# A change to a kernel

A Trainium2 kernel in raw Bass. Each change is traced through the code before it is run; then its result is given, and at the end why.

## The inputs

From the reference program:

~~~python
kernel_name = 'mk_adj_resnorm_d2_adj_r2_d04b25'
~~~

The reference program's inputs, by name, type and shape:

~~~text
x: float32 [64, 128, 384]
adj: float32 [64, 128, 128]
L0_gnn_Wq: float32 [384, 384]
L0_gnn_Wk: float32 [384, 384]
L0_gnn_Wv: float32 [384, 384]
L0_gnn_bv: float32 [384]
L0_gnn_Wo: float32 [384, 384]
L0_gnn_bo: float32 [384]
L1_gnn_wq: float32 [384, 384]
L1_gnn_bq: float32 [384]
L1_gnn_wk: float32 [384, 384]
L1_gnn_bk: float32 [384]
L1_gnn_wv: float32 [384, 384]
L1_gnn_bv: float32 [384]
L1_gnn_wo: float32 [384, 384]
L1_gnn_bo: float32 [384]
L1_gnn_w1: float32 [384, 1536]
L1_gnn_b1: float32 [1536]
L1_gnn_w2: float32 [1536, 384]
L1_gnn_b2: float32 [384]
L1_gnn_alpha1: float32 [384]
L1_gnn_gamma1: float32 [384]
L1_gnn_alpha2: float32 [384]
L1_gnn_gamma2: float32 [384]
~~~

## The kernel

This version passes the check below. Parts that the changes do not touch are left out, as marked.

~~~python
from contextlib import ExitStack
import concourse.bass as bass
from concourse import mybir
F32 = mybir.dt.float32
F32R = mybir.dt.float32r
ALU = mybir.AluOpType
ACT = mybir.ActivationFunctionType
AX = mybir.AxisListType
P = 128
D = 384
DC = D // P
G = 4
TOK = G * P
HIGH, LOW = 0, 1
# ... lines 15 to 18 left out
def at_least(eng, sem, value):
    if isinstance(value, int) and value <= 0:
        return
    eng.wait_ge(sem, value)
def at_least_apart(eng, sem, value, passed):
    if isinstance(value, int):
        at_least(eng, sem, value)
    else:
        eng.wait_ge(sem, value)
        eng.sem_inc(passed, 1)
def walk_tiles(eng, tiles, body):
    for p in range(2):
        body(p, 0, p)
    with eng.Fori(1, tiles // 2 - 1) as pair:
        for p in range(2):
            body(pair * 2 + p, pair, p)
# ... lines 35 to 41 stand in the diff
    SCALE = float(D if masked else DH) ** -0.5
    HB = 4
    NB = heads // HB
    DHP = 32 if DH == 32 else 64
    OC = heads * DHP // P
    HPC = P // DHP
    blocks = []
    for c in range(DC):
        for h in range(heads):
            r0, r1 = max(h * DH, c * P), min((h + 1) * DH, (c + 1) * P)
            if r0 < r1:
                blocks.append((c, h, r0 - c * P, r1 - r0))
    NBLK = len(blocks)
# ... lines 55 to 61 left out
    rms = alpha_in is not None
    given = xT_in is not None
    XS = 0 if given else DC
    USE = {"X": 0, "K": XS, "Q": XS + DC, "V": XS + 2 * DC}
    USES = XS + 2 * DC + G
    HIGHS = XS + 2 * DC
    XP = 2 if given else 1
    with ExitStack() as ctx:
        def sb(name, shape, dt=F32):
            return ctx.enter_context(nc.sbuf_tensor(f"{tag}_{name}", shape, dt))
        def sem(name):
            return ctx.enter_context(nc.semaphore(f"{tag}_{name}"))
        ident = sb("ident", [P, P])
        w_qkv = [sb(f"w_{n}", [P, 2, DC, D], F32R) for n in "qkv"]
        w_o = sb("w_o", [P, 2, OC, D], F32R)
        bv_b = sb("bv_b", [P, D])
        bo_b = sb("bo_b", [P, D])
        if biased:
            bq_c = sb("bq_c", [P, DC])
            bqs_c = sb("bqs_c", [P, DC])
            bk_c = sb("bk_c", [P, DC])
# ... lines 83 to 89 stand in the diff
        if given:
            xT_raw = sb("xT_raw", [P, 2, TOK])
        qT = sb("qT", [P, 2, 2, DC, TOK], F32R)
        kT = sb("kT", [P, 2, 2, DC, TOK], F32R)
        k_blk = sb("k_blk", [P, 2, 2, NBLK, P], F32R)
        v = sb("v", [P, 2, G, heads, DHP])
        scores = sb("scores", [P, heads, P])
        probs = sb("probs", [P, 2, heads, P])
        pT = sb("pT", [P, max(heads, OC * 3), P])
        oT = sb("oT", [P, 2, OC, P], F32R)
        y = sb("y", [P, 2, D])
        o_nat = sb("o_nat", [P, 2, D])
        row_max = sb("row_max", [P, 2, heads])
        neg_max = sb("neg_max", [P, 2, heads])
        row_abs = sb("row_abs", [P, 2, heads])
        row_sum = sb("row_sum", [P, 2, heads])
        inv_sum = sb("inv_sum", [P, 2, heads])
        weight = sb("weight", [P, 2, heads])
        stats = sb("stats", [P, 6])
        mean_var = sb("mean_var", [P, 2, 2])
        scalars = sb("scalars", [P, 4])
        minus_half = sb("minus_half", [P, 1])
        bank = ctx.enter_context(nc.psum_tensor(f"{tag}_bank", [P, 8, 512], F32))
        s_bank = bank[:, 0:NB, :]
        t_bank = bank[:, 3:5, :]
        j_bank = bank[:, 5:7, :]
        o_bank = bank[:, 7, :]
        w_loaded = [sem(f"w_loaded{i}") for i in range(4)]
        vectors_loaded = sem("vectors_loaded")
        bias_scaled = sem("bias_scaled")
        blk_zeroed = sem("blk_zeroed")
        zeroed = sem("zeroed")
# ... lines 122 to 128 stand in the diff
        xT_low = sem("xT_low")
        adj_loaded = [sem(f"adj_loaded{i}") for i in range(2)]
        k_blk_loaded = [sem(f"k_blk_loaded{i}") for i in range(2)]
        stored = [sem(f"stored{i}") for i in range(2)]
        j_ready = sem("j_ready")
        s_ready = sem("s_ready")
        t_ready = sem("t_ready")
        pv_ready = sem("pv_ready")
        op_ready = sem("op_ready")
        high_done = sem("high_done")
        exp_done = sem("exp_done")
        pT_ready = sem("pT_ready")
        o_high_done = sem("o_high_done")
        j_done = sem("j_done")
        s_read = sem("s_read")
        neg_max_ready = sem("neg_max_ready")
        abs_done = sem("abs_done")
        inv_ready = sem("inv_ready")
        weight_ready = sem("weight_ready")
# ... lines 148 to 151 left out
        xb_ready = sem("xb_ready")
# ... lines 153 to 159 left out
        if given:
            xT_v = xT_in.rearrange("(c p) (t n) -> t p c n", p=P, n=TOK)
        second = scores[:, :, :].rearrange("p h k -> p (h k)") if given else x_nat[:, 1, :, :].rearrange("p g d -> p (g d)")
# ... lines 163 to 166 left out
        FIRST = [("X", c) for c in range(XS)] + [(k, c) for k in "KQ" for c in range(DC)] + [("V", g) for g in range(G)]
        if given:
            EARLY = [[], [], [], []]
            BEFORE = [[("K", 0)], [("K", 2)], [("Q", 1), ("Q", 2)], [("V", 1)]]
            AFTER = [[("K", 1)], [("Q", 0)], [("V", 0)], [("V", 2), ("V", 3)]]
            EXPS = [{"start": 10, "pT": 12}] * G
        else:
            EARLY = [[("X", 0), ("X", 1)], [], [], []]
            BEFORE = [[("X", 2)], [("K", 2), ("Q", 0)], [("Q", 2), ("V", 0)], [("V", 2)]]
            AFTER = [[("K", 0), ("K", 1)], [("Q", 1)], [("V", 1)], [("V", 3)]]
            EXPS = [{("X", 1): 4, "pT": 8, ("K", 0): 12}, {"start": 5, ("K", 2): 9, "pT": 12},
                    {"start": 5, ("Q", 2): 8, "pT": 12}, {"start": 4, "pT": 12}]
        is_last = lambda t: isinstance(t, int) and t == TILES - 1
        block = ctx.enter_context(nc.Block())
        weights = [(stage[0], wk_in, w_qkv[1], 1.0), (stage[1], wq_in, w_qkv[0], SCALE),
                   (stage[2], wv_in, w_qkv[2], 1.0), (stage[3], wo_in, w_o, 1.0)]
        W_READY = {"K": 1, "Q": 2, "V": 3, "O": 4}
        vectors = [(bv_b, bv_in), (bo_b, bo_in)] + ([(alpha_b, alpha_in), (gamma_b, gamma_in)] if rms else [])
        columns = [(bq_c, bq_in), (bk_c, bk_in)] if biased else []
        n_vectors = len(vectors) + len(columns)
        n_wo = 1 if DHP == DH else heads
        @block.sync
        def _(sp):
# ... lines 190 to 192 left out
            def load_x(t, p):
                sp.dma_start(x_nat[:, p, :, :], x_v[bass.ds(t, 1)].rearrange("a p g d -> p (a g) d")).then_inc(x_loaded[p], 16)
            def stage_xT(t):
                sp.dma_start(x_nat[:, t, :, :].rearrange("p g d -> p (g d)"),
# ... lines 197 to 202 left out
            def load_adj(t, p):
                sp.dma_start(adj[:, p, :, :], adj_v[bass.ds(t, 1)].rearrange("a p g d -> p (a g) d")).then_inc(adj_loaded[p], 16)
# ... lines 205 to 212 left out
                        sp.dma_start(
                            k_blk[r:r + DH, g % 2, :, :, :].rearrange("p s (c j) k -> p (s c) j k", j=HB)[:, :, j, :].bitcast(F32),
                            kT[r:r + DH, p, :, :, g * P:(g + 1) * P].rearrange("p s c k -> p (s c) k").bitcast(F32),
                        ).then_inc(k_blk_loaded[g % 2], 16)
                else:
                    for i, (c, _, r, rows) in enumerate(blocks):
                        sp.dma_start(k_blk[r:r + rows, g % 2, :, i, :].bitcast(F32),
                                     kT[r:r + rows, p, :, c, g * P:(g + 1) * P].bitcast(F32)).then_inc(k_blk_loaded[g % 2], 16)
            def store(t, g):
                n = t * G + g
                at_least_apart(sp, fin_ready, n + 1, sp_passed)
                sp.dma_start(out_v[bass.ds(t, 1), g].rearrange("a p d -> p (a d)"), o_nat[:, g % 2, :]).then_inc(stored[g % 2], 16)
# ... lines 225 to 231 stand in the diff
                with nc.allow_non_contiguous_dma(reason="bias columns, 384 elements once"):
                    sp.dma_start(dst[:, :], src.rearrange("(c p) -> p c", p=P)).then_inc(vectors_loaded, 16)
            for dst, src in vectors:
                sp.dma_start(dst[:, :], src.rearrange("(a d) -> a d", a=1).to_broadcast([P, D])).then_inc(vectors_loaded, 16)
            load_w(2)
            load_adj(0, 0)
            if given:
                stage_xT(1)
            if DHP == DH:
                load_w(3)
            else:
                sp.wait_ge(zeroed, 2)
                for h in range(heads):
                    r = (h % HPC) * DHP
                    sp.dma_start(stage[3][r:r + DH, h // HPC, :], wo_in[h * DH:(h + 1) * DH, :]).then_inc(w_loaded[3], 16)
            sp.wait_ge(blk_zeroed, 1)
            load_k_blk(0, 0, 0)
            sp.wait_ge(blk_zeroed, 2)
            load_k_blk(0, 0, 1)
            if given:
                for i in range(2):
                    sp.wait_ge(xT_low, (i + 1) * DC)
                    load_x(i, i)
            else:
                sp.wait_ge(w_low, 2)
                load_x(1, 1)
            load_adj(1, 1)
            def tile(t, pair, p):
                if is_last(t):
                    for i in range(2):
                        sp.wait_ge(stored[i], 16 * G // 2)
                    for dst, src, loaded in ahead:
                        sp.dma_start(dst, src).then_inc(loaded, 16)
                for g in range(G):
                    if not (is_last(t) and g >= 2):
                        load_k_blk(t + (g + 2) // G, (p + (g + 2) // G) % 2, (g + 2) % G)
                    more = not (isinstance(t, int) and t >= TILES - 2)
                    if g < DC and more and given:
                        load_xT(t, p, g)
                    if g == 3 and more:
                        at_least_apart(sp, xb_ready, (t + 1) * G, sp_passed)
                        load_x(t + 2, p)
                    if g == 3 and more:
                        at_least_apart(sp, s_read, (t * G + G) * NB, sp_passed)
                        load_adj(t + 2, p)
                    if g >= 2:
                        store(t, g - 2)
                    elif not (isinstance(t, int) and t == 0):
                        store(t - 1, g + 2)
            walk_tiles(sp, TILES, tile)
            store(TILES - 1, 2)
            store(TILES - 1, 3)
            for i in range(2):
                sp.wait_ge(stored[i], 16 * B // 2)
        @block.tensor
        def _(pe):
            def free_j(u):
                at_least(pe, j_done, u - 1)
            def have_xT(t):
                if given:
                    at_least(pe, xT_low, (t + 1) * DC)
                else:
                    at_least(pe, j_done, t * USES + XS)
            def project(t, pair, p, kind, i):
                u = t * USES + USE[kind] + i
                dst = j_bank[:, (p * USES + USE[kind] + i) % 2, :]
                if kind == "X":
                    if i == 0:
                        at_least(pe, x_loaded[p], 16 * (pair + 1))
                    free_j(u)
                    for g in range(G):
                        mm = pe.transpose(dst[:, g * P:(g + 1) * P], x_nat[:, p, g, i * P:(i + 1) * P], ident[:, :])
                elif kind in "QK":
# ... lines 305 to 308 left out
                    for k, (c, a, b) in enumerate(todo):
                        mm = pe.matmul(dst, w[:, a, c, i * P:(i + 1) * P], xT[:, p % XP, b, c, :],
                                       start=k == 0, stop=k == len(todo) - 1)
                else:
# ... lines 313 to 315 left out
                    for k, (c, a, b) in enumerate(todo):
                        mm = pe.matmul(dst[:, 0:D], xT[:, p % XP, a, c, i * P:(i + 1) * P], w_qkv[2][:, b, c, :],
                                       start=k == 0, stop=k == len(todo) - 1)
                mm.then_inc(j_ready, 1)
            def score(t, p, g):
                n = t * G + g
                at_least(pe, k_blk_loaded[g % 2], 16 * (HB if DH == 32 else NBLK) * (t * 2 + g // 2 + 1))
                at_least(pe, j_done, t * USES + USE["V"])
                for b in range(NB):
                    mine = [r for r in runs if r[3] // HB == b]
                    at_least(pe, s_read, (n - 1) * NB + b + 1)
                    for k, (c, i, m, h) in enumerate(mine):
                        for a, part in enumerate(PARTS):
                            col = (h % HB) * P
                            mm = pe.matmul(s_bank[:, b, col:col + m * P], qT[:, p, part[0], c, g * P:(g + 1) * P],
                                           k_blk[:, g % 2, part[1], i:i + m, :],
                                           start=k == 0 and a == 0, stop=k == len(mine) - 1 and a == 2,
                                           skip_group_check=len(mine) > 1)
                    mm.then_inc(s_ready, 1)
# ... lines 335 to 342 left out
                    mm.then_inc(t_ready, 1)
            def attend(t, p, g):
                n = t * G + g
                at_least(pe, j_done, t * USES + USE["V"] + g + 1)
                at_least(pe, y_ready, n)
                for h in range(heads):
                    if h % HB == 0:
                        at_least(pe, pT_ready, n * NB + h // HB + 1)
                    r = (h % HPC) * DHP
                    c = h // HPC
                    mm = pe.matmul(o_bank[r:r + DHP, c * P:(c + 1) * P], v[:, p, g, h, :], pT[:, h, :],
                                   start=True, stop=True)
# ... lines 355 to 360 stand in the diff
                    mm = pe.matmul(o_bank[:, 0:D], oT[:, a, c, :], w_o[:, b, c, :],
                                   start=k == 0, stop=k == len(todo) - 1)
                mm.then_inc(op_ready, 1)
            pe.wait_ge(const_made, 2)
            for kind, i in FIRST:
# ... lines 366 to 373 stand in the diff
                    if g < G - 1:
                        score(t, p, g + 1)
                    elif not last:
                        score(t + 1, 1 - p, 0)
                    if not last:
                        for kind, i in EARLY[g]:
                            project(t + 1, pair + p, 1 - p, kind, i)
                    if g > 0:
                        output(t, g - 1)
                    elif not (isinstance(t, int) and t == 0):
                        output(t - 1, G - 1)
                    if not last:
# ... lines 386 to 393 left out
            walk_tiles(pe, TILES, tile)
            output(TILES - 1, G - 1)
        @block.scalar
        def _(act):
            def high_w(i):
                st, _, dst, scale = weights[i]
                act.wait_ge(w_loaded[i], 16 * (n_wo if i == 3 else 1))
                act.activation(dst[:, HIGH, :, :], st, ACT.Copy, scale=scale).then_inc(w_high, 1)
            def high(t, p, kind, i):
                at_least(act, j_ready, t * USES + USE[kind] + i + 1)
                src = j_bank[:, (p * USES + USE[kind] + i) % 2, :]
                if kind == "X":
                    op = act.activation(xT[:, 0, HIGH, i, :], src, ACT.Copy)
                else:
                    dst = (qT if kind == "Q" else kT)[:, p, HIGH, i, :]
                    if biased:
                        op = act.activation(dst, src, ACT.Identity, bias=(bqs_c if kind == "Q" else bk_c)[:, i:i + 1])
                    else:
                        op = act.activation(dst, src, ACT.Copy)
# ... lines 413 to 425 left out
                at_least(act, t_ready, n * NB + q + 1)
                act.activation(pT[:, q * HB:(q + 1) * HB, :].rearrange("p h k -> p (h k)"),
                               t_bank[:, (NB * g + q) % 2, :], ACT.Copy).then_inc(pT_ready, 1)
            def high_o(t, g):
                at_least(act, pv_ready, t * G + g + 1)
                act.activation(oT[:, HIGH, :, :].rearrange("p c k -> p (c k)"), o_bank[:, 0:OC * P],
                               ACT.Copy).then_inc(o_high_done, 1)
            def high_xT(pair, p, c):
                k = p * DC + c
                at_least(act, xT_loaded[k % 2], 16 * (pair * DC + k // 2 + 1))
                act.activation(xT[:, p, HIGH, c, :], xT_raw[:, k % 2, :], ACT.Copy).then_inc(xT_high, 1)
            def high_staged(i, c):
# ... lines 438 to 449 stand in the diff
                act.activation(bqs_c[:, :], bq_c[:, :], ACT.Copy, scale=SCALE).then_inc(bias_scaled, 1)
                act.wait_ge(bias_scaled, 1)
            for kind, i in FIRST:
                if kind in "KQ":
                    high(0, 0, kind, i)
                if (kind, i) == ("K", 0):
                    high_w(2)
            high_w(3)
            for c in range(DC):
                if given:
                    high_staged(1, c)
            for h in range(heads):
                exp(0, 0, h)
            def tile(t, pair, p):
                for g in range(G):
                    last = is_last(t)
                    nt, ng = (t, g + 1) if g < G - 1 else (t + 1, 0)
                    done = 0
                    def exps(mark):
                        nonlocal done
                        if not (last and g == G - 1):
                            upto = heads * EXPS[g].get(mark, 0) // 12
                            for h in range(done, upto):
                                exp(nt, ng, h)
                            done = max(done, upto)
                    def highs(uses):
                        for kind, i in uses:
                            if kind != "V" and not last:
                                high(t + 1, 1 - p, kind, i)
                            exps((kind, i))
                    if given and g > 0 and not (isinstance(t, int) and t >= TILES - 2):
# ... lines 481 to 491 left out
            walk_tiles(act, TILES, tile)
        @block.vector
        def _(dve):
# ... lines 495 to 497 left out
            def low_w(i):
                st, _, dst, scale = weights[i]
                dve.wait_ge(w_high, i + 1)
                dve.scalar_tensor_tensor(out=dst[:, LOW, :, :], in0=st, scalar=scale,
                                         in1=dst[:, HIGH, :, :].bitcast(F32), op0=ALU.mult,
                                         op1=ALU.subtract).then_inc(w_low, 1)
            def evacuate(t, p, kind, i):
                u = t * USES + USE[kind] + i
                src = j_bank[:, (p * USES + USE[kind] + i) % 2, :]
                if kind == "V":
                    at_least(dve, j_ready, u + 1)
                    op = dve.tensor_tensor(v[:, p, i, :, 0:DH], src[:, 0:D].rearrange("p (h d) -> p h d", h=heads),
                                           bv_b[:, :].rearrange("p (h d) -> p h d", h=heads), ALU.add)
                else:
                    at_least(dve, high_done, t * HIGHS + USE[kind] + i + 1)
                    if kind == "X":
                        dst, hi = xT[:, 0, LOW, i, :], xT[:, 0, HIGH, i, :]
                    else:
                        k = qT if kind == "Q" else kT
                        dst, hi = k[:, p, LOW, i, :], k[:, p, HIGH, i, :]
                    if biased and kind != "X":
                        op = dve.scalar_tensor_tensor(out=dst, in0=src, scalar=(bqs_c if kind == "Q" else bk_c)[:, i:i + 1],
                                                      in1=hi.bitcast(F32), op0=ALU.add, op1=ALU.subtract)
                    else:
                        op = dve.tensor_tensor(dst, src, hi.bitcast(F32), ALU.subtract)
                op.then_inc(j_done, 1)
            def add_adjacency(t, pair, p, g):
                n = t * G + g
                if g == 0:
                    at_least(dve, adj_loaded[p], 16 * (pair + 1))
                at_least(dve, exp_done, n * NB)
                if masked:
                    at_least(dve, abs_done, n)
                for h in range(heads):
                    if h % HB == 0:
                        at_least_apart(dve, s_ready, n * NB + h // HB + 1, dve_passed)
                    op = dve.tensor_tensor_reduce(out=scores[:, h, :], in0=s_bank[:, h // HB, (h % HB) * P:(h % HB + 1) * P],
                                                  in1=adj[:, p, g, :], scale=1.0, scalar=LOWEST, op0=ALU.add,
                                                  op1=ALU.max, accum_out=row_max[:, g % 2, h:h + 1])
                    if h % HB == HB - 1:
                        op.then_inc(s_read, 1)
                    if h % HB == HB - 1:
                        q = h // HB
                        at_least(dve, s_read, n * NB + q + 1)
                        dve.tensor_scalar(neg_max[:, g % 2, q * HB:(q + 1) * HB], row_max[:, g % 2, q * HB:(q + 1) * HB],
                                          -1.0, None, ALU.mult).then_inc(neg_max_ready, 1)
            def largest(t, g):
                dve.tensor_reduce(row_abs[:, g % 2, :], scores[:, :, :], AX.X, ALU.max,
                                  apply_absolute_value=True).then_inc(abs_done, 1)
            def weigh(t, g):
                n = t * G + g
                at_least(dve, exp_done, (n + 1) * NB)
                dst = inv_sum if masked else weight
                dve.reciprocal(dst[:, g % 2, :], row_sum[:, g % 2, :]).then_inc(inv_ready if masked else weight_ready, 1)
                if masked:
                    at_least(dve, inv_ready, n + 1)
                    at_least(dve, abs_done, n + 1)
                    dve.scalar_tensor_tensor(out=weight[:, g % 2, :], in0=row_abs[:, g % 2, :], scalar=0.0,
                                             in1=inv_sum[:, g % 2, :], op0=ALU.is_gt,
                                             op1=ALU.mult).then_inc(weight_ready, 1)
            def residual(t, p, g):
                n = t * G + g
                at_least(dve, op_ready, n + 1)
                at_least(dve, xb_ready, n + 1)
                at_least(dve, fin_ready, n - 1)
                dve.tensor_tensor(y[:, g % 2, :], o_bank[:, 0:D], xb[:, g % 2, :], ALU.add).then_inc(y_ready, 1)
            def moments(t, g):
                n = t * G + g
                at_least(dve, y_ready, n + 1)
                dve.bn_stats(stats[:, :], y[:, g % 2, :]).then_inc(stats_ready, 1)
                at_least_apart(dve, stats_ready, n + 1, dve_passed)
                dve.bn_aggr(mean_var[:, g % 2, :], stats[:, :]).then_inc(mean_var_ready, 1)
            def low_o(t, g):
                at_least(dve, o_high_done, t * G + g + 1)
                dve.tensor_tensor(oT[:, LOW, :, :].rearrange("p c k -> p (c k)"), o_bank[:, 0:OC * P],
                                  oT[:, HIGH, :, :].rearrange("p c k -> p (c k)").bitcast(F32),
                                  ALU.subtract).then_inc(o_low_done, 1)
            def low_staged(i, c):
# ... lines 576 to 587 stand in the diff
                        dve.wait_ge(bias_scaled, 1)
                if (kind, i) == ("K", 1):
                    low_w(2)
                    if DHP != DH:
# ... lines 592 to 605 stand in the diff
                    final = last and g == G - 1
                    nt, npair, np_, ng = (t, pair, p, g + 1) if g < G - 1 else (t + 1, pair + p, 1 - p, 0)
                    if not final:
                        add_adjacency(nt, npair, np_, ng)
                    if not last:
                        for kind, i in EARLY[g]:
                            evacuate(t + 1, 1 - p, kind, i)
                    if g > 0:
                        residual(t, p, g - 1)
                        moments(t, g - 1)
                    elif not (isinstance(t, int) and t == 0):
                        residual(t - 1, 1 - p, G - 1)
                    if not last:
                        for kind, i in BEFORE[g]:
                            evacuate(t + 1, 1 - p, kind, i)
                    if g == 0 and not (isinstance(t, int) and t == 0):
                        moments(t - 1, G - 1)
                    if masked and not final:
                        largest(nt, ng)
                    if not final and given:
                        weigh(nt, ng)
# ... lines 627 to 629 left out
                    if not final and not given:
                        weigh(nt, ng)
                    low_o(t, g)
            walk_tiles(dve, TILES, tile)
            residual(TILES - 1, 1, G - 1)
            moments(TILES - 1, G - 1)
        @block.gpsimd
        def _(pool):
# ... lines 638 to 645 left out
            STEPS = 5 if rms else 3
            def add_bo(t, pair, p, g):
                n = t * G + g
                if g == 0:
                    at_least(pool, x_loaded[p], 16 * (pair + 1))
                at_least(pool, y_ready, n - 1)
                pool.tensor_tensor(xb[:, g % 2, :], x_nat[:, p, g, :], bo_b[:, :], ALU.add).then_inc(xb_ready, 1)
# ... lines 653 to 660 left out
            def finish(t, g):
                n = t * G + g
                at_least(pool, mean_var_ready, n + 1)
                at_least_apart(pool, stored[g % 2], 16 * (t * 2 + g // 2), pool_passed)
                mean, var = mean_var[:, g % 2, 0:1], mean_var[:, g % 2, 1:2]
                done = n * STEPS
                if rms:
                    pool.tensor_tensor(scalars[:, 0:1], mean, mean, ALU.mult).then_inc(pool_step, 1)
                    at_least_apart(pool, pool_step, done + 1, pool_passed)
                    pool.tensor_scalar(scalars[:, 1:2], scalars[:, 0:1], var, RMS_EPS, ALU.add, ALU.add).then_inc(pool_step, 1)
                    done = done + 1
                else:
                    pool.tensor_scalar(scalars[:, 1:2], var, LN_EPS, None, ALU.add).then_inc(pool_step, 1)
                pool.wait_ge(pool_step, done + 1)
                pool.tensor_tensor(scalars[:, 2:3], scalars[:, 1:2], minus_half[:, :], ALU.pow).then_inc(pool_step, 1)
                at_least_apart(pool, pool_step, done + 2, pool_passed)
                if rms:
                    pool.tensor_tensor(o_nat[:, g % 2, :], y[:, g % 2, :], alpha_b[:, :], ALU.mult).then_inc(pool_step, 1)
                    at_least_apart(pool, pool_step, done + 3, pool_passed)
                    pool.tensor_scalar(o_nat[:, g % 2, :], o_nat[:, g % 2, :], scalars[:, 2:3], 1.0,
                                       ALU.mult, ALU.mult).then_inc(pool_step, 1)
                    at_least_apart(pool, pool_step, done + 4, pool_passed)
                    pool.tensor_tensor(o_nat[:, g % 2, :], o_nat[:, g % 2, :], gamma_b[:, :], ALU.add).then_inc(fin_ready, 1)
                else:
                    pool.tensor_scalar(scalars[:, 3:4], mean, scalars[:, 2:3], -1.0, ALU.mult, ALU.mult).then_inc(pool_step, 1)
                    at_least_apart(pool, pool_step, done + 3, pool_passed)
                    pool.tensor_scalar(o_nat[:, g % 2, :], y[:, g % 2, :], scalars[:, 2:3], scalars[:, 3:4],
                                       ALU.mult, ALU.add).then_inc(fin_ready, 1)
            def low_xT(t, p, c):
                at_least(pool, xT_high, (t + 2) * DC + c + 1)
                pool.tensor_tensor(xT[:, p, LOW, c, :], xT_raw[:, (p * DC + c) % 2, :], xT[:, p, HIGH, c, :].bitcast(F32),
# ... lines 692 to 694 left out
            def tile(t, pair, p):
                for g in range(G):
                    if g > 0:
                        finish(t, g - 1)
                    elif not (isinstance(t, int) and t == 0):
                        finish(t - 1, G - 1)
                    if g < G - 1:
                        normalise(t, g + 1)
                        add_bo(t, pair, p, g + 1)
                    elif not is_last(t):
                        normalise(t + 1, 0)
                        add_bo(t + 1, pair + p, 1 - p, 0)
                    if given and g > 0 and not (isinstance(t, int) and t >= TILES - 2):
                        low_xT(t, p, g - 1)
# ... lines 709 to 715 stand in the diff
    LAG = 2
    TURN = 6
    RING = 3
    with ExitStack() as ctx:
        def sb(name, shape, dt=F32):
            return ctx.enter_context(nc.sbuf_tensor(f"ff_{name}", shape, dt))
        def sem(name):
            return ctx.enter_context(nc.semaphore(f"ff_{name}"))
        ident = sb("ident", [P, P])
        w1 = sb("w1", [P, 2, DC, FF], F32R)
        w2 = sb("w2", [P, 2, FC, D], F32R)
        b1_c = sb("b1_c", [P, FC])
# ... lines 728 to 734 stand in the diff
        act_out = sb("act_out", [P, 2, TOK])
        gT = sb("gT", [P, RING, 2, TOK], F32R)
        y = sb("y", [P, G, D])
        z = sb("z", [P, G, D])
        o_nat = sb("o_nat", [P, G, D])
        stats = sb("stats", [P, 2, G, 6])
        mean_var = sb("mean_var", [P, 2, G, 2])
        ms = sb("ms", [P, 6, G])
        minus_half = sb("minus_half", [P, G])
        bank = ctx.enter_context(nc.psum_tensor("ff_bank", [P, 8, 512], F32))
        f_bank = bank[:, 0:2, :]
        x_bank = bank[:, 2:4, :]
# ... lines 747 to 751 left out
        w_low = sem("w_low")
        x_loaded = sem("x_loaded")
        stored = sem("stored")
# ... lines 755 to 779 left out
        block = ctx.enter_context(nc.Block())
        is_last = lambda t: isinstance(t, int) and t == TILES - 1
        PC = D // P
# ... lines 783 to 785 left out
        stages = [first_piece[:, :, :], as_stage(hb[:, 1, :, :]), as_stage(xg[:, 1, :, :]), as_stage(o_nat[:, :, :]),
# ... lines 787 to 790 left out
        for i in range(PIECES):
            k = (i // 2) * PC
            if i % 2 == 0:
                part, src = w1[:, :, :, k * P:(k + PC) * P], w1_v[:, :, k * P:(k + PC) * P]
            else:
                part, src = w2[:, :, k:k + PC, :], w2_v[:, k:k + PC, :]
            pieces.append((stages[i % len(stages)], part, src))
        w_loaded = [first_loaded] + [sem(f"w_loaded{i}") for i in range(1, PIECES)]
        SPLIT = [-1, -1] + [PC * (i // 2 - 1) + i % 2 for i in range(2, PIECES)]
        vectors = [(b2_b, b2_in), (gamma_b, gamma_in), (alpha_b, alpha_in)]
        @block.sync
        def _(sp):
            def load_piece(i):
                if i >= len(stages):
                    sp.wait_ge(w_low, i - len(stages) + 1)
                st, _, src = pieces[i]
                sp.dma_start(st, src).then_inc(w_loaded[i], 16)
            def load_x(t):
                sp.dma_start(x_nat[:, :, :], x_v[bass.ds(t, 1)].rearrange("a p g d -> p (a g) d")).then_inc(x_loaded, 16)
            with nc.allow_non_contiguous_dma(reason="bias column, 1536 elements once"):
                sp.dma_start(b1_c[:, :], b1_in.rearrange("(c p) -> p c", p=P)).then_inc(b1_loaded, 16)
            for i in range(1, 4):
                load_piece(i)
            for dst, src in vectors:
                sp.dma_start(dst[:, :], src.rearrange("(a d) -> a d", a=1).to_broadcast([P, D])).then_inc(vectors_loaded, 16)
            load_x(0)
            for i in range(4, PIECES):
                load_piece(i)
            def load(t):
                sp.dma_start(h_nat[:, :, :], h_v[bass.ds(t, 1)].rearrange("a p g d -> p (a g) d")).then_inc(h_loaded, 16)
                load_x(t)
            def tile(t, pair, p):
                if not is_last(t):
                    at_least_apart(sp, hT_psum, (t + 1) * DC, sp_passed)
                    at_least_apart(sp, sums_ready, 2 * (t + 1), sp_passed)
                    load(t + 1)
                if not (isinstance(t, int) and t == 0):
                    at_least_apart(sp, fin_ready, t * G, sp_passed)
                    sp.dma_start(out_v[bass.ds(t - 1, 1)].rearrange("a p g d -> p (a g) d"), o_nat[:, :, :]).then_inc(stored, 16)
            walk_tiles(sp, TILES, tile)
            sp.wait_ge(fin_ready, TILES * G)
            sp.dma_start(out_v[TILES - 1], o_nat[:, :, :]).then_inc(stored, 16)
            sp.wait_ge(stored, 16 * TILES)
        @block.tensor
        def _(pe):
            def turn(t, p, c):
                if c == 0:
                    at_least(pe, h_loaded, 16 * (t + 1))
                at_least(pe, hT_low, t * DC + c - 1)
                for g in range(G):
                    mm = pe.transpose(x_bank[:, (p + c) % 2, g * P:(g + 1) * P], h_nat[:, g, c * P:(c + 1) * P], ident[:, :])
                mm.then_inc(hT_psum, 1)
            def first(t, p, m):
                if m == 0:
                    at_least(pe, hT_low, (t + 1) * DC)
                if isinstance(t, int) and t == 0 and m % PC == 0:
                    pe.wait_ge(w_low, 2 * (m // PC) + 1)
                at_least(pe, silu_done, t * FC + m - 1)
                todo = [(c, a, b) for c in range(DC) for a, b in PARTS]
                for k, (c, a, b) in enumerate(todo):
                    mm = pe.matmul(f_bank[:, m % 2, :], w1[:, a, c, m * P:(m + 1) * P], hT[:, p, b, c, :],
                                   start=k == 0, stop=k == len(todo) - 1)
                mm.then_inc(f_ready, 1)
            def second(t, m):
                at_least(pe, g_low, t * FC + m + 1)
                if isinstance(t, int) and t == 0 and m % PC == 0:
                    pe.wait_ge(w_low, 2 * (m // PC) + 2)
                for g in range(G):
                    if m == 0:
                        at_least(pe, y_ready, (t - 1) * G + g + 1)
                    for k, (a, b) in enumerate(PARTS):
                        mm = pe.matmul(y_bank[:, g, 0:D], gT[:, m % RING, a, g * P:(g + 1) * P], w2[:, b, m, :],
# ... lines 863 to 872 left out
            def tile(t, pair, p):
                for m in range(FC):
# ... lines 875 to 877 left out
                    elif not (isinstance(t, int) and t == 0):
                        second(t - 1, FC + m - LAG)
                    if TURN <= m < TURN + DC and not is_last(t):
                        turn(t + 1, 1 - p, m - TURN)
            walk_tiles(pe, TILES, tile)
            for m in range(FC - LAG, FC):
                second(TILES - 1, m)
        @block.scalar
        def _(act):
            def high_pieces(step):
                for i, (st, dst, _) in enumerate(pieces):
                    if SPLIT[i] == step:
                        act.wait_ge(w_loaded[i], 16)
                        act.activation(dst[:, HIGH], st, ACT.Copy).then_inc(w_high, 1)
# ... lines 892 to 898 left out
            def tile(t, pair, p):
                for m in range(FC):
# ... lines 901 to 907 left out
                    if isinstance(t, int) and t == 0:
                        high_pieces(m)
                    if TURN <= m < TURN + DC and not is_last(t):
                        high_hT(t + 1, 1 - p, m - TURN)
            walk_tiles(act, TILES, tile)
        @block.vector
        def _(dve):
            dve.memset(minus_half[:, :], -0.5).then_inc(const_made, 1)
            def low_pieces(step):
                for i, (st, dst, _) in enumerate(pieces):
                    if SPLIT[i] == step:
                        dve.wait_ge(w_high, i + 1)
                        dve.tensor_tensor(dst[:, LOW], st, dst[:, HIGH].bitcast(F32), ALU.subtract).then_inc(w_low, 1)
# ... lines 921 to 927 left out
            def moments(src, which, g, ready, count, stats_done, done):
                at_least(dve, ready, count)
                dve.bn_stats(stats[:, which, g, :], src[:, g, :]).then_inc(stats_done, 1)
                at_least_apart(dve, stats_done, count, dve_passed)
                dve.bn_aggr(mean_var[:, which, g, :], stats[:, which, g, :]).then_inc(done, 1)
# ... lines 933 to 944 left out
            def after(t, p, step):
# ... lines 946 to 948 left out
                elif step == 2:
                    for g in range(G):
                        moments(y, 0, g, y_ready, t * G + g + 1, y_stats, y_moments)
                elif 4 <= step < 4 + G:
                    second_sum(t, p, step - 4)
                    moments(z, 1, step - 4, z_ready, t * G + step - 4 + 1, z_stats, z_moments)
            def tile(t, pair, p):
                for m in range(FC):
# ... lines 957 to 960 left out
                    if isinstance(t, int) and t == 0:
                        low_pieces(m)
                    if TURN <= m < TURN + DC and not is_last(t):
                        low_hT(t + 1, 1 - p, m - TURN)
                    if not (isinstance(t, int) and t == 0):
                        after(t - 1, 1 - p, m)
            walk_tiles(dve, TILES, tile)
            for step in range(FC):
                after(TILES - 1, 1, step)
        @block.gpsimd
        def _(pool):
# ... lines 972 to 977 left out
            STEPS = 5
            def sums(t, p):
                at_least(pool, h_loaded, 16 * (t + 1))
                at_least(pool, y_ready, G * (t - 1))
                pool.tensor_tensor(hb[:, p, :, :], h_nat[:, :, :], b2_b[:, :].unsqueeze(1).to_broadcast([P, G, D]),
                                   ALU.add).then_inc(sums_ready, 1)
                at_least(pool, x_loaded, 16 * (t + 1))
                at_least(pool, z_ready, G * (t - 1))
                pool.tensor_tensor(xg[:, p, :, :], x_nat[:, :, :], gamma_b[:, :].unsqueeze(1).to_broadcast([P, G, D]),
                                   ALU.add).then_inc(sums_ready, 1)
            def norms(t):
                done = 1 + t * STEPS
# ... lines 990 to 992 left out
                at_least(pool, pool_step, done + 1)
                pool.tensor_tensor(ms[:, 1, :], ms[:, 0, :], var, ALU.add).then_inc(pool_step, 1)
                at_least_apart(pool, pool_step, done + 2, pool_passed)
                pool.tensor_scalar(ms[:, 0, :], ms[:, 1, :], RMS_EPS, None, ALU.add).then_inc(pool_step, 1)
                at_least(pool, pool_step, done + 3)
# ... lines 998 to 1002 left out
                at_least(pool, pool_step, done + 4)
                pool.tensor_tensor(ms[:, 4, :], ms[:, 3, :], minus_half[:, :], ALU.pow).then_inc(pool_step, 1)
                at_least_apart(pool, pool_step, done + 5, pool_passed)
            def finish(t, g):
                mean = mean_var[:, 1, g, 0:1]
                at_least_apart(pool, stored, 16 * t, pool_passed)
# ... lines 1009 to 1013 left out
            def tile(t, pair, p):
                if not (isinstance(t, int) and t == 0):
                    norms(t - 1)
                    for g in range(G):
                        finish(t - 1, g)
                if isinstance(t, int) and t == 0:
                    pool.wait_ge(w_low, PIECES)
                if not is_last(t):
                    sums(t + 1, 1 - p)
            walk_tiles(pool, TILES, tile)
            norms(TILES - 1)
            for g in range(G):
                finish(TILES - 1, g)
def build(nc, x, xT, adj, q0, k0, v0, bv0, o0, bo0, q1, bq1, k1, bk1, v1, bv1, o1, bo1,
# ... lines 1028 to 1043 stand in the diff
        'L1_gnn_alpha2', 'L1_gnn_gamma2']
_TURNED = ['L0_gnn_Wq', 'L0_gnn_Wk', 'L0_gnn_Wv', 'L0_gnn_Wo']
def kernel(**inputs):
    import numpy as _np
    import concourse.bacc as _bacc
    from concourse import mybir as _mybir
    from concourse.bass_utils import run_bass_kernel_spmd as _run
    nc = _bacc.Bacc("TRN2", target_bir_lowering=False, num_devices=1)
    arrays, args = {}, []
    for name in _INS:
        a = _np.asarray(inputs["x"]).reshape(-1, 384).T if name == "x_turned" else _np.asarray(inputs[name])
        a = _np.ascontiguousarray(a.T if name in _TURNED else a)
        arrays[f"in_{name}_dram"] = a
        args.append(nc.dram_tensor(f"in_{name}_dram", a.shape, _mybir.dt.from_np(a.dtype), kind="ExternalInput").ap())
# ... lines 1058 to 1061 left out
~~~

## The check

Each version is built for the chip and then run in the instruction-level simulator with its race detector on. The run must end, and the outputs must be finite and agree with the reference within bounds. A version can fail by a data race, a semaphore race, a deadlock, NaN or inf, wrong values, a read of memory that it has not written, or a refusal by the build. The simulator fills memory that was never written with NaN and refuses most reads of bytes that still belong to an earlier tile. The race detector takes semaphore waits and drains, with what follows from them, as order. Queue order serves between TensorE's matmuls and transposes, except in the row-tile case below; on another engine it does not order a compute instruction's write after an earlier compute instruction's read, whatever the distance. It also counts as data races, when nothing orders them, two engines on one PSUM bank and 32-partition quadrant, reads included; two matmuls from different row tiles of one tiling mode into one bank and quadrant; and two Pool instructions in which different Q7 cores both read or both write the same 16 partitions, the cores being counted from each operand's start partition. A wait on an engine's compute instruction covers its earlier compute instructions. Most reads of SBUF or PSUM bytes last written under another tensor's name are refused, padding included.

## Change 1, to the kernel above

~~~diff
--- before.py
+++ after.py
@@ -35,7 +35,8 @@
     for p in range(2):
         body(tiles - 2 + p, tiles // 2 - 1, p)
 def attention_pass(nc, tag, x_in, xT_in, adj_in, wq_in, wk_in, wv_in, wo_in, bq_in, bk_in, bv_in, bo_in,
-                   alpha_in, gamma_in, out, heads, masked, ahead=()):
+                   alpha_in, gamma_in, out, heads, masked,
+                   x_nat, x_loaded, x_ahead, ahead):
     B = x_in.shape[0]
     TILES = B // G
     DH = D // heads
@@ -83,7 +84,6 @@
         if rms:
             alpha_b = sb("alpha_b", [P, D])
             gamma_b = sb("gamma_b", [P, D])
-        x_nat = sb("x_nat", [P, 2, G, D])
         xb = sb("xb", [P, 2, D])
         adj = sb("adj", [P, 2, G, P])
         xT = sb("xT", [P, XP, 2, DC, TOK], F32R)
@@ -122,7 +122,6 @@
         const_made = sem("const_made")
         w_high = sem("w_high")
         w_low = sem("w_low")
-        x_loaded = [sem(f"x_loaded{i}") for i in range(2)]
         xT_staged = [sem(f"xT_staged{i}") for i in range(2)]
         xT_loaded = [sem(f"xT_loaded{i}") for i in range(2)]
         xT_high = sem("xT_high")
@@ -225,7 +224,7 @@
             load_w(0)
             if given:
                 stage_xT(0)
-            else:
+            elif not x_ahead:
                 load_x(0, 0)
             load_w(1)
             for dst, src in columns:
@@ -355,6 +354,8 @@
                 mm.then_inc(pv_ready, 1)
             def output(t, g):
                 n = t * G + g
+                if isinstance(t, int) and t == 0 and g == 0:
+                    pe.wait_ge(w_low, W_READY["O"])
                 at_least(pe, o_low_done, n + 1)
                 todo = [(c, a, b) for c in range(OC) for a, b in PARTS]
                 for k, (c, a, b) in enumerate(todo):
@@ -366,8 +367,8 @@
                 if kind != "X" and i == 0:
                     pe.wait_ge(w_low, W_READY[kind])
                 project(0, 0, 0, kind, i)
-            score(0, 0, 0)
-            pe.wait_ge(w_low, W_READY["O"])
+                if (kind, i) == ("V", 0):
+                    score(0, 0, 0)
             def tile(t, pair, p):
                 for g in range(G):
                     last = is_last(t)
@@ -438,12 +439,15 @@
                 act.wait_ge(xT_staged[i], 16)
                 act.activation(xT[:, i, HIGH, c, :], x_nat[:, i, :, :].rearrange("p g d -> p (g d)")[:, c * TOK:(c + 1) * TOK],
                                ACT.Copy).then_inc(xT_high, 1)
+            if given:
+                high_w(0)
             for c in range(DC):
                 if given:
                     high_staged(0, c)
                 else:
                     high(0, 0, "X", c)
-            high_w(0)
+            if not given:
+                high_w(0)
             high_w(1)
             if biased:
                 act.wait_ge(vectors_loaded, 16 * n_vectors)
@@ -576,12 +580,14 @@
                 dve.wait_ge(xT_high, i * DC + c + 1)
                 dve.tensor_tensor(xT[:, i, LOW, c, :], x_nat[:, i, :, :].rearrange("p g d -> p (g d)")[:, c * TOK:(c + 1) * TOK],
                                   xT[:, i, HIGH, c, :].bitcast(F32), ALU.subtract).then_inc(xT_low, 1)
-            for c in range(DC):
-                if given:
+            if given:
+                low_w(0)
+                for c in range(DC):
                     low_staged(0, c)
             for kind, i in FIRST:
                 if (kind, i) == ("K", 0):
-                    low_w(0)
+                    if not given:
+                        low_w(0)
                     low_w(1)
                     dve.wait_ge(vectors_loaded, 16 * n_vectors)
                     if biased:
@@ -592,14 +598,15 @@
                         dve.wait_ge(w_low, 3)
                         dve.memset(v[:, :, :, :, DH:DHP].rearrange("p a g h d -> p (a g h) d"), 0.0).then_inc(zeroed, 1)
                 evacuate(0, 0, kind, i)
+                if (kind, i) == ("V", 0):
+                    add_adjacency(0, 0, 0, 0)
+            if masked:
+                largest(0, 0)
+            weigh(0, 0)
             low_w(3)
             for c in range(DC):
                 if given:
                     low_staged(1, c)
-            add_adjacency(0, 0, 0, 0)
-            if masked:
-                largest(0, 0)
-            weigh(0, 0)
             def tile(t, pair, p):
                 for g in range(G):
                     last = is_last(t)
@@ -709,7 +716,7 @@
             walk_tiles(pool, TILES, tile)
             finish(TILES - 1, G - 1)
 def feed_forward_pass(nc, x_in, h_in, w1_in, b1_in, w2_in, b2_in, alpha_in, gamma_in, out,
-                      h_nat, h_loaded, first_piece, first_loaded):
+                      x_nat, h_nat, h_loaded, first_piece, first_loaded):
     TILES = x_in.shape[0] // G
     FF = w1_in.shape[1]
     FC = FF // P
@@ -728,7 +735,6 @@
         b2_b = sb("b2_b", [P, D])
         alpha_b = sb("alpha_b", [P, D])
         gamma_b = sb("gamma_b", [P, D])
-        x_nat = sb("x_nat", [P, G, D])
         hb = sb("hb", [P, 2, G, D])
         xg = sb("xg", [P, 2, G, D])
         hT = sb("hT", [P, 2, 2, DC, TOK], F32R)
@@ -1028,16 +1034,26 @@
           w1, b1, w2, b2, alpha1, gamma1, alpha2, gamma2, out):
     x1 = nc.dram_tensor("x1", x.shape, F32, kind="Internal").ap()
     h1 = nc.dram_tensor("h1", x.shape, F32, kind="Internal").ap()
-    attention_pass(nc, "a0", x, xT, adj, q0, k0, v0, o0, None, None, bv0, bo0, None, None, x1, 12, True)
     with ExitStack() as ctx:
-        h_nat = ctx.enter_context(nc.sbuf_tensor("h_nat", [P, G, D], F32))
-        w1_piece = ctx.enter_context(nc.sbuf_tensor("w1_piece", [P, DC, D], F32))
-        h_loaded = ctx.enter_context(nc.semaphore("h_loaded"))
-        piece_loaded = ctx.enter_context(nc.semaphore("piece_loaded"))
+        def sb(name, shape):
+            return ctx.enter_context(nc.sbuf_tensor(name, shape, F32))
+        def sem(name):
+            return ctx.enter_context(nc.semaphore(name))
+        x_nat = sb("x_nat", [P, 2, G, D])
+        x_loaded = [[sem(f"x_loaded{a}{i}") for i in range(2)] for a in range(2)]
+        ahead = [(x_nat[:, 0, :, :], x1[0:G].rearrange("g p d -> p g d"), x_loaded[1][0])]
+        attention_pass(nc, "a0", x, xT, adj, q0, k0, v0, o0, None, None, bv0, bo0, None, None, x1, 12, True,
+                       x_nat, x_loaded[0], False, ahead)
+        h_nat = sb("h_nat", [P, G, D])
+        w1_piece = sb("w1_piece", [P, DC, D])
+        h_loaded = sem("h_loaded")
+        piece_loaded = sem("piece_loaded")
         ahead = [(h_nat[:, :, :], h1[0:G].rearrange("g p d -> p g d"), h_loaded),
                  (w1_piece[:, :, :], w1.rearrange("(c p) n -> p c n", p=P)[:, :, 0:D], piece_loaded)]
-        attention_pass(nc, "a1", x1, None, adj, q1, k1, v1, o1, bq1, bk1, bv1, bo1, alpha1, gamma1, h1, 8, False, ahead)
-        feed_forward_pass(nc, x1, h1, w1, b1, w2, b2, alpha2, gamma2, out, h_nat, h_loaded, w1_piece, piece_loaded)
+        attention_pass(nc, "a1", x1, None, adj, q1, k1, v1, o1, bq1, bk1, bv1, bo1, alpha1, gamma1, h1, 8, False,
+                       x_nat, x_loaded[1], True, ahead)
+        feed_forward_pass(nc, x1, h1, w1, b1, w2, b2, alpha2, gamma2, out,
+                          x_nat[:, 0, :, :], h_nat, h_loaded, w1_piece, piece_loaded)
 _INS = ['x', 'x_turned', 'adj', 'L0_gnn_Wq', 'L0_gnn_Wk', 'L0_gnn_Wv', 'L0_gnn_bv', 'L0_gnn_Wo', 'L0_gnn_bo',
         'L1_gnn_wq', 'L1_gnn_bq', 'L1_gnn_wk', 'L1_gnn_bk', 'L1_gnn_wv', 'L1_gnn_bv', 'L1_gnn_wo', 'L1_gnn_bo',
         'L1_gnn_w1', 'L1_gnn_b1', 'L1_gnn_w2', 'L1_gnn_b2', 'L1_gnn_alpha1', 'L1_gnn_gamma1',
~~~

### Trace

1. Hunks in order.
 - `attention_pass` takes `x_nat`, `x_loaded`, `x_ahead`, `ahead` from outside.
 - Its own `x_nat` and `x_loaded` go.
 - `load_x(0, 0)` is skipped when `x_ahead`.
 - PE: the wait on `W_READY["O"]` moves into `output(0, 0)`, and `score(0, 0, 0)` moves behind `("V", 0)`.
 - ACT: with `given`, `high_w(0)` comes before `high_staged(0, c)`.
 - DVE: `low_w(0)` comes before `low_staged(0, c)`; `add_adjacency(0,0,0,0)` follows `evacuate` of `("V", 0)`; `largest` and `weigh` precede `low_w(3)`.
 - `feed_forward_pass` receives its `x_nat` as `x_nat[:, 0, :, :]`.
 - `build` makes `x_nat` and two pairs of `x_loaded`, and gives pass a0 an `ahead` entry from `x1[0:G]` into `x_nat[:, 0, :, :]`.

2. Semaphore counts of the shared `x_loaded`. Pass a0 uses `x_loaded[0]` and a1 uses `x_loaded[1]`. In a1 the skipped `load_x(0, 0)` would have given 16 to `x_loaded[1][0]`; the `ahead` DMA gives that 16 instead. The wait `at_least(pe, x_loaded[p], 16 * (pair + 1))` at pair 0 needs 16, at pair 1 needs 32, which `load_x(2, 0)` completes. The feed-forward pass keeps its own `x_loaded`. The counts agree.

3. Is `x1[0:G]` in DRAM before the ahead DMA reads it? The last tile runs `sp.wait_ge(stored[i], 16 * G // 2)`, which is 32 for each i. Tile 0 makes two stores on each of `stored[0]` and `stored[1]`. Could a later store's early increments fill the 32, as the Trainium skill's page on DMA warns for two DMAs in flight on one semaphore? `finish` waits `stored[g % 2]` at 16 * (t * 2 + g // 2) before it rewrites `o_nat`, so the next store on that semaphore starts only after the earlier one is complete. The DRAM source is ordered.

4. Is the destination free? For a0 the destination is `x_nat[:, 0, :, :]`, not a buffer of its own as `h_nat` is. Its last user is tile T-2 (T = TILES, even), with p = 0: pool's `add_bo` reads `x_nat[:, p, g, :]` for g = 0..3. The ordinary reuse of that slot is guarded by `at_least_apart(sp, xb_ready, (t + 1) * G, sp_passed)`, but only under `if g == 3 and more`, and `more` is false for t >= TILES - 2. So at tile T-2 this wait is absent, and the ahead block at T-1 waits only on `stored`. Any cover must come from another wait.

5. Which `fin_ready` waits has SP passed by then? At T-2, g = 2 gives `store(T-2, 0)` and g = 3 gives `store(T-2, 1)`, the latter waiting for `fin_ready` at (T-2)*4 + 2. Then SP enters `tile` for T-1 and issues the ahead DMA before its own g loop; `store(T-2, 2)` and `store(T-2, 3)` come later.

 Pool's order in tile T-2:
 - g = 0: finish(T-3, 3), normalise(T-2, 1), add_bo(T-2, 1).
 - g = 1: finish(T-2, 0), normalise(T-2, 2), add_bo(T-2, 2).
 - g = 2: finish(T-2, 1), normalise(T-2, 3), add_bo(T-2, 3).

 The `fin_ready` that SP saw is that of finish(T-2, 1), which precedes add_bo(T-2, 3). It covers the reads for groups 0, 1 and 2. It does not cover the read of `x_nat[:, 0, 3, :]`.

6. Could another SP wait cover group 3? SP's other waits in tile T-2 lie in `load_k_blk(T-1, 0)` and `load_k_blk(T-1, 1)`, whose wait lines are left out (205 to 212). What these loads need is the K projection of T-1, and slot `g % 2` of `k_blk` released by score(T-2, 2) and score(T-2, 3). K(2) is in `BEFORE[1]`, evacuated by DVE at g = 1 of T-2. Score(T-2, 3) is issued by PE at g = 2, before output(T-2, 1). But finish(T-2, 1), hence add_bo(T-2, 3), depends on output(T-2, 1) through `residual` and `moments`. Neither thing implies add_bo(T-2, 3).

 The DVE reader of that xb result is `residual(T-2, 3)`, run at g = 0 of tile T-1; it is no prerequisite of those loads. `load_xT` and `load_adj` are also under `more`. No printed wait orders pool's read of group 3 before the DMA write of slot 0.

7. How near is the collision? After finish(T-2, 1), pool still runs normalise(T-2, 3) and then add_bo(T-2, 3), while SP only has to issue one store and pass two long-met `stored` counts unless its k_blk loads hold it. The DMA may overwrite `x_nat[:, 0, 3, :]` with x1 while the addition reads x. Even where the timing is kind, a detector that follows waits finds a Pool read and a DMA write with no order between them.

8. The other passes over `x_nat`. In a1 the ahead targets are `h_nat` and `w1_piece`, separate buffers, so the fault is a0's only. The feed-forward pass reuses slot 0 after a1's block; growth there is one extra slot of 4 * 384 * 4 = 6144 bytes per partition.

9. The PE move. `score(0,0,0)` after V0 writes banks 0 to NB - 1; V1 to V3 use banks 5 and 6. DVE evacuates V0, runs `add_adjacency`, then evacuates V1. PE puts the score before V1, so neither engine waits on a later one of the other. `weigh(0, 0)` waits for `exp_done`, and ACT reaches `exp(0, 0, h)` after `high_w(3)` and `high_staged(1, c)`, neither needing `low_w(3)`. No cycle shows.

10. The moved `low_w(3)`. ACT's first `exp` was formerly behind DVE's `low_w(3)` through `neg_max_ready`; now it is not. If `stage[3]` lay in `probs`, that would be a second race, as would `scores` for `add_adjacency`. The definition of `stage` is among left-out lines, so this stays open. The wait in `output(0, 0)` still guards the reading of `w_o`.

11. The reordered ACT and DVE starts. `high_w(0)` then the `high_staged` calls give `w_high` 1 before `xT_high`; DVE's `low_w(0)` waits `w_high` at 1 and then `xT_high`. The order matches on both engines.

12. Weighing. The reads of groups 0 to 2 are closed by `fin_ready`; that of group 3 is not closed. The a0 ahead DMA against add_bo(T-2, 3) does not depend on schedule for the detector and comes late in the first pass. An overlap of `stage[3]` with `probs` or `scores` would also be a data race, met sooner. The forecast is a data race on `x_nat`; the remaining doubt is in the hidden waits of `load_k_blk`.

Verdict before the run: it fails with a data race (chance of passing: 9 in 100).

### Result

The version failed with a data race.

~~~text
RaceCondition: Single-core race (core 0)
READ(x_nat) without proper synchronization with prior op WRITE(x_nat) that updates x_loaded10 to 16, but this READ only waited on x_loaded10 >= 0. The prior op is SDMA packets on HWDGE queue of SP (qSPDynamicHW) engines 0,1,2,3,4,5,6,7,8,9,10,11,12,13,14,15 (#388 on engine 0).
Prior Instruction I-523 :  SP DMACopy wait:S[a0_stored1]>=32 out=[dt.float32@x_nat_set:[[3072, 128], [384, 4], [1, 384]]] in=[dt.float32@x1_set:[[384, 128], [49152, 4], [1, 384]]] queue=qSPDynamicHW mode=Copy oob_is_err=True cce_op=AluOpType.bypass single_packet=False ant_dge_precooked=True  update:S[x_loaded10]+=16
Current Instruction I-5494 :  PL TensorTensor wait:S[a0_y_ready]>=58 out=[dt.float32@a0_xb_set+384:[[768, 128], [1, 384]]] in=[dt.float32@x_nat_set+1152:[[3072, 128], [1, 384]], dt.float32@a0_bo_b_set:[[384, 128], [1, 384]]] op=AluOpType.add  update:S[a0_xb_ready]++1
~~~

## Trying a fix

Step 5 found it: the Pool read's `a0_y_ready` wait of 58 is n - 1, so n = 59, group 3 of tile 14; offset 1152 is 3 * 384 in slot 0. The write waits on `a0_stored1` alone. A repair needs SP to wait for `xb_ready` 60.

~~~diff
--- before.py
+++ after.py
@@ -260,4 +260,5 @@
                     for i in range(2):
                         sp.wait_ge(stored[i], 16 * G // 2)
+                    sp.wait_ge(xb_ready, t * G)
                     for dst, src, loaded in ahead:
                         sp.dma_start(dst, src).then_inc(loaded, 16)
~~~

At t = 15 the wait counts 60 additions, so it covers n = 59 and the earlier reads of slot 0. That addition needs `residual(T-2, 1)` and loads SP has already issued, so no cycle shows. Later `xb_ready` increments follow the counted ones on Pool. The risk is a fault in pass a1 or the feed-forward pass, which the first race hid; a staging overlap behind the moved `low_w(3)` remains possible there. Chance of passing: 84 in 100.

The patched version passed the check.

The run confirms the cure in the simulator, not on a chip: 60 additions end with the slot's last read. The first of them, for group 0 of tile 0, is not in the printed lines, but the wait of `residual` for `n + 1` agrees with the count. The try's "needs SP to wait for `xb_ready` 60" is too strict: `fin_ready` at 59 comes from finish(T-2, 2), which follows that addition on Pool, so a wait for it would order the write too. The try's "waits on `a0_stored1` alone" is wrong, since `for i in range(2)` also waits on `stored[0]`. The line runs in both passes, so pass a1, whose targets are `h_nat` and `w1_piece`, gets order it does not need. SP's later issues in tile 15 are held meanwhile. The staging overlap left possible did not appear.

## Why change 1 failed

Reuse of a slot must follow its last read, and engines synchronize only through semaphores (the Trainium skill's page on the architecture). A wait that orders the DMA's source does not by itself order its destination. Before the change, `x_nat` was private to each pass and the first pass had no ahead load, so the false `more` in the last tiles did no harm. A chip could add x1 instead of x (timing not run).

The trace in hindsight. The trace found the real cause; steps 4 and 5 decided it, and step 6 closed off the other covers. Step 6 rested partly on the left-out waits of `load_k_blk`; the failing run shows that they do not order the read. Its list of SP's other waits in tile T-2 was also incomplete: SP issues `load_k_blk(T-2, 2)` and `load_k_blk(T-2, 3)` at g = 0 and 1, and the run shows the same of their waits.

Step 10 left open whether `stage[3]` overlaps `scores` or `probs`. The patched version keeps the moved `low_w(3)` and passes, so no such race shows in the simulator in either attention pass. The same run bears out that the reordered starts of steps 9 and 11 end without deadlock. None of these hunks was run alone.

To carry over. When a prefetch for the next pass is pointed at a buffer the current pass still uses, find the last access to each group in that slot and check that the issuing queue's waits order the prefetch after it, through that access's own semaphore or one that follows from it, especially where the ordinary reuse guard is switched off for the final tiles.
